# Second-layer attention heads: constant fills divided between the Vector and GpSimd engines, and new step windows for the row-maxima work

A Trainium2 kernel in raw Bass, reviewed for correctness before it was run.

## The reference

~~~python
import numpy as np
import jax
import jax.numpy as jnp
def _softmax(x, axis=-1):
    return jax.nn.softmax(x, axis=axis)
def _gelu(x):
    return jax.nn.gelu(x, approximate=True)
def _silu(x):
    return jax.nn.silu(x)
def _sigmoid(x):
    return jax.nn.sigmoid(x)
def _layernorm(x, axis=-1, eps=1e-05):
    m = jnp.mean(x, axis=axis, keepdims=True)
    v = jnp.var(x, axis=axis, keepdims=True)
    return (x - m) / jnp.sqrt(v + eps)
def _scatter_add(tgt, idx, src, axis=0):
    return tgt.at[idx].add(src)
def _segment_sum(src, seg, n):
    return jax.ops.segment_sum(src, seg, n)
kernel_name = 'mk_macaron_d2_jaxref_r8_6fb5b3'
def setup_inputs(seed: int=0):
    np.random.seed(seed)
    _w = jnp.asarray
    def _L0_attn_setup():
        import math
        import jax, jax.numpy as jnp
        import numpy as np
        B, S, E, H = (1, 256, 256, 16)
        QL, KL = (192, 64)
        DN, DR, DV = (128, 64, 128)
        DQ = DN + DR
        ROPE_BASE = 10000.0
        EPS = 1e-06
        def _rope_cache(seq_len):
            inv_freq = 1.0 / ROPE_BASE ** (np.arange(0, DR, 2, dtype=np.float32) / DR)
            t = np.arange(seq_len, dtype=np.float32)
            freqs = np.outer(t, inv_freq)
            emb = np.concatenate([freqs, freqs], axis=-1)
            return (jnp.asarray(np.cos(emb)), jnp.asarray(np.sin(emb)))
        def _rmsnorm(x, w):
            return x * jax.lax.rsqrt(jnp.mean(x * x, axis=-1, keepdims=True) + EPS) * w
        def _apply_rope(x, cos, sin):
            b, s, h, d = x.shape
            xr = x.reshape(b, s, h, d // 2, 2)
            x = jnp.concatenate([xr[..., 0], xr[..., 1]], axis=-1)
            rot = jnp.concatenate([-x[..., d // 2:], x[..., :d // 2]], axis=-1)
            return x * cos[None, :, None, :] + rot * sin[None, :, None, :]
        key = jax.random.key(seed)
        ks = jax.random.split(key, 8)
        w = lambda k, shape, fan_in: jax.random.normal(k, shape, jnp.float32) / math.sqrt(fan_in)
        return {'x': jax.random.normal(ks[0], (B, S, E), jnp.float32), 'w_q_a': w(ks[1], (E, QL), E), 'q_a_ln': jnp.ones((QL,), jnp.float32), 'w_q_b': w(ks[2], (QL, H * DQ), QL), 'w_kv_a': w(ks[3], (E, KL + DR), E), 'kv_a_ln': jnp.ones((KL,), jnp.float32), 'w_kv_b': w(ks[4], (KL, H * (DN + DV)), KL), 'w_out': w(ks[5], (H * DV, E), H * DV)}
    _L0_attn_in = _L0_attn_setup()
    def _L0_ffn_setup():
        import jax, jax.numpy as jnp
        import numpy as np
        B, S, D = (4, 512, 256)
        DFF = 4 * D
        CAPACITY = 0.125
        K = int(CAPACITY * S)
        key = jax.random.key(seed)
        ks = jax.random.split(key, 8)
        sc = 1.0 / np.sqrt(D)
        return {'x': jax.random.normal(ks[0], (B, S, D), dtype=jnp.float32), 'W_r': jax.random.normal(ks[1], (D, 1), dtype=jnp.float32) * sc, 'b_r': jnp.zeros((1,), dtype=jnp.float32), 'W1': jax.random.normal(ks[2], (D, DFF), dtype=jnp.float32) * sc, 'b1': jnp.zeros((DFF,), dtype=jnp.float32), 'W2': jax.random.normal(ks[3], (DFF, D), dtype=jnp.float32) * (1.0 / np.sqrt(DFF)), 'b2': jnp.zeros((D,), dtype=jnp.float32), 'position_ids': jnp.arange(B * S, dtype=jnp.int64 if jax.config.jax_enable_x64 else jnp.int32).reshape(B, S), 'cache_position': jnp.arange(S, dtype=jnp.int64 if jax.config.jax_enable_x64 else jnp.int32)}
    _L0_ffn_in = _L0_ffn_setup()
    def _L1_attn_setup():
        import math
        import jax, jax.numpy as jnp
        import numpy as np
        N_HEADS = 16
        ROPE_BASE = 10000.0
        def _rope(x):
            B, H, S, D = x.shape
            half = D // 2
            inv_freq = 1.0 / ROPE_BASE ** (jnp.arange(half, dtype=jnp.float32) / half)
            ang = jnp.arange(S, dtype=jnp.float32)[:, None] * inv_freq[None, :]
            cos, sin = (jnp.cos(ang), jnp.sin(ang))
            x1 = x[..., 0::2]
            x2 = x[..., 1::2]
            o1 = x1 * cos - x2 * sin
            o2 = x1 * sin + x2 * cos
            return jnp.stack([o1, o2], axis=-1).reshape(B, H, S, D)
        key = jax.random.key(seed)
        ks = jax.random.split(key, 5)
        B, S, E = (2, 256, 256)
        scale = 1.0 / math.sqrt(E)
        return {'x': jax.random.normal(ks[0], (B, S, E), dtype=jnp.float32), 'Wq': jax.random.normal(ks[1], (E, E), dtype=jnp.float32) * scale, 'Wk': jax.random.normal(ks[2], (E, E), dtype=jnp.float32) * scale, 'Wv': jax.random.normal(ks[3], (E, E), dtype=jnp.float32) * scale, 'Wo': jax.random.normal(ks[4], (E, E), dtype=jnp.float32) * scale}
    _L1_attn_in = _L1_attn_setup()
    def _L1_ffn_setup():
        import math
        import jax, jax.numpy as jnp
        import numpy as np
        DIM = 256
        RANK = 8
        B, T = (4, 512)
        def _orthogonal(key, n):
            a = jax.random.normal(key, (n, n), dtype=jnp.float32)
            q, r = jnp.linalg.qr(a)
            q = q * jnp.sign(jnp.diagonal(r))[None, :]
            return q
        key = jax.random.key(seed)
        kx, kf = jax.random.split(key)
        x = jax.random.normal(kx, (B, T, DIM), dtype=jnp.float32)
        fkeys = jax.random.split(kf, RANK)
        factors = jnp.stack([_orthogonal(fkeys[r], DIM) * (r + 1) ** (-0.5) for r in range(RANK)])
        bias = jnp.zeros((DIM,), dtype=jnp.float32)
        return {'x': x, 'factors': factors, 'bias': bias}
    _L1_ffn_in = _L1_ffn_setup()
    _d = {'L0_attn_x': _L0_attn_in['x'], 'L0_attn_w_q_a': _L0_attn_in['w_q_a'], 'L0_attn_q_a_ln': _L0_attn_in['q_a_ln'], 'L0_attn_w_q_b': _L0_attn_in['w_q_b'], 'L0_attn_w_kv_a': _L0_attn_in['w_kv_a'], 'L0_attn_kv_a_ln': _L0_attn_in['kv_a_ln'], 'L0_attn_w_kv_b': _L0_attn_in['w_kv_b'], 'L0_attn_w_out': _L0_attn_in['w_out'], 'L0_ffn_W_r': _L0_ffn_in['W_r'], 'L0_ffn_b_r': _L0_ffn_in['b_r'], 'L0_ffn_W1': _L0_ffn_in['W1'], 'L0_ffn_b1': _L0_ffn_in['b1'], 'L0_ffn_W2': _L0_ffn_in['W2'], 'L0_ffn_b2': _L0_ffn_in['b2'], 'L0_ffn_position_ids': _L0_ffn_in['position_ids'], 'L0_ffn_cache_position': _L0_ffn_in['cache_position'], 'L1_attn_Wq': _L1_attn_in['Wq'], 'L1_attn_Wk': _L1_attn_in['Wk'], 'L1_attn_Wv': _L1_attn_in['Wv'], 'L1_attn_Wo': _L1_attn_in['Wo'], 'L1_ffn_factors': _L1_ffn_in['factors'], 'L1_ffn_bias': _L1_ffn_in['bias']}
    _x0 = _d['L0_attn_x']
    _d['L0_attn_x'] = jax.random.normal(jax.random.fold_in(jax.random.key(seed), 1), (1, 2048, 256), dtype=_x0.dtype)
    del _x0
    return _d
def reference(L0_attn_x, L0_attn_w_q_a, L0_attn_q_a_ln, L0_attn_w_q_b, L0_attn_w_kv_a, L0_attn_kv_a_ln, L0_attn_w_kv_b, L0_attn_w_out, L0_ffn_W_r, L0_ffn_b_r, L0_ffn_W1, L0_ffn_b1, L0_ffn_W2, L0_ffn_b2, L0_ffn_position_ids, L0_ffn_cache_position, L1_attn_Wq, L1_attn_Wk, L1_attn_Wv, L1_attn_Wo, L1_ffn_factors, L1_ffn_bias):
    def _L0_attn_ref(x, w_q_a, q_a_ln, w_q_b, w_kv_a, kv_a_ln, w_kv_b, w_out):
        import math
        import jax, jax.numpy as jnp
        import numpy as np
        B, S, E, H = (1, 256, 256, 16)
        QL, KL = (192, 64)
        DN, DR, DV = (128, 64, 128)
        DQ = DN + DR
        ROPE_BASE = 10000.0
        EPS = 1e-06
        def _rope_cache(seq_len):
            inv_freq = 1.0 / ROPE_BASE ** (np.arange(0, DR, 2, dtype=np.float32) / DR)
            t = np.arange(seq_len, dtype=np.float32)
            freqs = np.outer(t, inv_freq)
            emb = np.concatenate([freqs, freqs], axis=-1)
            return (jnp.asarray(np.cos(emb)), jnp.asarray(np.sin(emb)))
        def _rmsnorm(x, w):
            return x * jax.lax.rsqrt(jnp.mean(x * x, axis=-1, keepdims=True) + EPS) * w
        def _apply_rope(x, cos, sin):
            b, s, h, d = x.shape
            xr = x.reshape(b, s, h, d // 2, 2)
            x = jnp.concatenate([xr[..., 0], xr[..., 1]], axis=-1)
            rot = jnp.concatenate([-x[..., d // 2:], x[..., :d // 2]], axis=-1)
            return x * cos[None, :, None, :] + rot * sin[None, :, None, :]
        b, s, _ = x.shape
        q = (_rmsnorm(x @ w_q_a, q_a_ln) @ w_q_b).reshape(b, s, H, DQ)
        q_nope, q_pe = (q[..., :DN], q[..., DN:])
        ckv = x @ w_kv_a
        c_kv, k_pe = (ckv[..., :KL], ckv[..., KL:])
        kv = (_rmsnorm(c_kv, kv_a_ln) @ w_kv_b).reshape(b, s, H, DN + DV)
        k_nope, v = (kv[..., :DN], kv[..., DN:])
        cos, sin = _rope_cache(s)
        q_pe = _apply_rope(q_pe, cos, sin)
        k_pe = _apply_rope(k_pe.reshape(b, s, 1, DR), cos, sin)
        qf = jnp.concatenate([q_nope, q_pe], axis=-1)
        kf = jnp.concatenate([k_nope, jnp.broadcast_to(k_pe, (b, s, H, DR))], axis=-1)
        scale = 1.0 / math.sqrt(DQ)
        scores = jnp.einsum('bqhd,bkhd->bhqk', qf, kf) * scale
        mask = jnp.tril(jnp.ones((s, s), dtype=bool))
        scores = jnp.where(mask[None, None], scores, jnp.finfo(scores.dtype).min)
        p = jax.nn.softmax(scores, axis=-1)
        o = jnp.einsum('bhqk,bkhd->bqhd', p, v).reshape(b, s, H * DV)
        return o @ w_out
    def _L0_ffn_ref(x, W_r, b_r, W1, b1, W2, b2, position_ids, cache_position):
        import jax, jax.numpy as jnp
        import numpy as np
        B, S, D = (4, 512, 256)
        DFF = 4 * D
        CAPACITY = 0.125
        K = int(CAPACITY * S)
        b, s, d = x.shape
        weights = jnp.einsum('bsd,do->bso', x, W_r).squeeze(-1) + b_r
        topk_vals, topk_idx = jax.lax.top_k(weights, K)
        threshold = topk_vals[:, -1]
        sel_mask = weights > threshold[:, None]
        xg = jnp.take_along_axis(x, topk_idx[..., None], axis=1)
        h = jax.nn.gelu(jnp.einsum('bkd,df->bkf', xg, W1) + b1)
        blk = jnp.einsum('bkf,fd->bkd', h, W2) + b2
        gate = (topk_vals > threshold[:, None]).astype(x.dtype)
        wg = jnp.take_along_axis(weights, topk_idx, axis=1)
        vals = blk * (wg * gate)[..., None]
        bidx = jnp.arange(b)[:, None]
        processed = jnp.zeros_like(x).at[bidx, topk_idx].add(vals)
        return processed + x * (~sel_mask)[..., None].astype(x.dtype)
    def _L1_attn_ref(x, Wq, Wk, Wv, Wo):
        import math
        import jax, jax.numpy as jnp
        import numpy as np
        N_HEADS = 16
        ROPE_BASE = 10000.0
        def _rope(x):
            B, H, S, D = x.shape
            half = D // 2
            inv_freq = 1.0 / ROPE_BASE ** (jnp.arange(half, dtype=jnp.float32) / half)
            ang = jnp.arange(S, dtype=jnp.float32)[:, None] * inv_freq[None, :]
            cos, sin = (jnp.cos(ang), jnp.sin(ang))
            x1 = x[..., 0::2]
            x2 = x[..., 1::2]
            o1 = x1 * cos - x2 * sin
            o2 = x1 * sin + x2 * cos
            return jnp.stack([o1, o2], axis=-1).reshape(B, H, S, D)
        B, S, E = x.shape
        H = N_HEADS
        D = E // H
        attn_scale = 1.0 / math.sqrt(E)
        def proj(W):
            return (x @ W.T).reshape(B, S, H, D).transpose(0, 2, 1, 3)
        q = _rope(proj(Wq))
        k = _rope(proj(Wk))
        v = proj(Wv)
        scores = jnp.einsum('bhsd,bhtd->bhst', q, k) * attn_scale
        causal = jnp.triu(jnp.ones((S, S), dtype=bool), k=1)
        scores = jnp.where(causal, -jnp.inf, scores)
        probs = jax.nn.softmax(scores, axis=-1)
        out = jnp.einsum('bhst,bhtd->bhsd', probs, v)
        out = out.transpose(0, 2, 1, 3).reshape(B, S, E)
        return out @ Wo.T
    def _L1_ffn_ref(x, factors, bias):
        import math
        import jax, jax.numpy as jnp
        import numpy as np
        DIM = 256
        RANK = 8
        B, T = (4, 512)
        def _orthogonal(key, n):
            a = jax.random.normal(key, (n, n), dtype=jnp.float32)
            q, r = jnp.linalg.qr(a)
            q = q * jnp.sign(jnp.diagonal(r))[None, :]
            return q
        rank = factors.shape[0]
        mixed = jnp.einsum('btd,rde->bte', x, factors)
        mixed = mixed / math.sqrt(rank) + bias
        return mixed
    x = L0_attn_x
    x = x + 0.5 * _L0_ffn_ref(_layernorm(x, axis=-1), L0_ffn_W_r, L0_ffn_b_r, L0_ffn_W1, L0_ffn_b1, L0_ffn_W2, L0_ffn_b2, L0_ffn_position_ids, L0_ffn_cache_position)
    x = x + _L0_attn_ref(_layernorm(x, axis=-1), L0_attn_w_q_a, L0_attn_q_a_ln, L0_attn_w_q_b, L0_attn_w_kv_a, L0_attn_kv_a_ln, L0_attn_w_kv_b, L0_attn_w_out)
    x = x + 0.5 * _L0_ffn_ref(_layernorm(x, axis=-1), L0_ffn_W_r, L0_ffn_b_r, L0_ffn_W1, L0_ffn_b1, L0_ffn_W2, L0_ffn_b2, L0_ffn_position_ids, L0_ffn_cache_position)
    x = x + 0.5 * _L1_ffn_ref(_layernorm(x, axis=-1), L1_ffn_factors, L1_ffn_bias)
    x = x + _L1_attn_ref(_layernorm(x, axis=-1), L1_attn_Wq, L1_attn_Wk, L1_attn_Wv, L1_attn_Wo)
    x = x + 0.5 * _L1_ffn_ref(_layernorm(x, axis=-1), L1_ffn_factors, L1_ffn_bias)
    return x
_drawn_inputs = setup_inputs
def setup_inputs(seed=0):
    import zlib
    import numpy as np
    out = dict(_drawn_inputs(seed))
    spreads = {'L0_attn_q_a_ln': (1.0, 0.542),
     'L0_attn_kv_a_ln': (1.0, 0.549),
     'L0_ffn_b1': (0.0, 0.412),
     'L0_ffn_b2': (0.0, 0.338),
     'L1_ffn_bias': (0.0, 0.1)}
    factors = {'L1_attn_Wq': 6.16, 'L1_attn_Wk': 5.503}
    for name, (base, spread) in spreads.items():
        noise = np.random.default_rng([zlib.crc32(name.encode()), seed]).standard_normal(out[name].shape)
        drawn = base * np.exp(spread * noise) if base else spread * noise
        out[name] = jnp.asarray(drawn.astype(out[name].dtype))
    for name, factor in factors.items():
        out[name] = (out[name] * factor).astype(out[name].dtype)
    return out
~~~

## The kernel before

This version passed the check below.

Parts that the change does not touch are left out, as marked.

~~~python
import numpy as np
from contextlib import ExitStack
import concourse.bass as bass
from concourse import mybir
F32 = mybir.dt.float32
F32R = mybir.dt.float32r
BF16 = mybir.dt.bfloat16
ALU = mybir.AluOpType
ACT = mybir.ActivationFunctionType
AX = mybir.AxisListType
P = 128
TOKENS = 2048
DIM = 256
NT = TOKENS // P
ND = DIM // P
CH = 512
NCH = TOKENS // CH
TPC = CH // P
DFF = 1024
NF = DFF // P
CAPACITY = 64
H0 = 16
QL, KL = 192, 64
DN, DR, DV = 128, 64, 128
DQ = DN + DR
SCALE0 = 1.0 / float(np.sqrt(DQ))
RMS_EPS = 1e-6
PAIRS = H0 // 2
KT_PER_PAIR = sum(TPC * (j + 1) for j in range(NCH))
H1, D1 = 16, 16
SCALE1 = 1.0 / float(np.sqrt(DIM))
GROUP = 4
NG = H1 // GROUP
SLOT = 64
RANK = 8
LN_EPS = 1e-5
MASKED = -1e30
# ... lines 38 to 61 left out
class Core:
# ... lines 63 to 79 left out
    def sb(self, name, shape, dt, ctx=None):
        return (ctx or self.ctx).enter_context(self.nc.sbuf_tensor(name, shape, dt))
    def sem(self, name):
        s = self.nc.alloc_semaphore(name)
# ... lines 84 to 194 left out
def routed_ffn_stage(core, tag, first=False):
    nc, inp, x = core.nc, core.inp, core.x
    with ExitStack() as ctx:
# ... lines 198 to 213 left out
        bank = [ctx.enter_context(nc.psum_tensor(f"{tag}_bank{i}", [P, CH], F32)) for i in range(8)]
# ... lines 215 to 375 left out
def mixed_ffn_stage(core, tag, out=None):
    nc, x, inp = core.nc, core.x, core.inp
    with ExitStack() as ctx:
# ... lines 379 to 383 left out
        bank = [ctx.enter_context(nc.psum_tensor(f"{tag}_bank{i}", [P, CH], F32)) for i in range(8)]
# ... lines 385 to 387 left out
        with nc.Block() as block:
            @block.gpsimd
            def _(pool):
                if first:
                    for r in range(1, RANK):
                        pool.wait_ge(factors_loaded, 16 * RANK)
                        earlier = factors[:, 0] if r == 1 else core.mixed[:]
                        if r > 1:
                            pool.wait_ge(summed, r - 1)
                        nc.gpsimd.tensor_tensor(core.mixed[:], earlier, factors[:, r], ALU.add).then_inc(summed, 1)
            @block.vector
            def _(dve):
# ... lines 400 to 463 left out
def latent_projections(core, qa_t, key_hi, key_lo, latent):
    nc, inp = core.nc, core.inp
    W = QL + KL + DR
    with ExitStack() as ctx:
# ... lines 468 to 477 left out
        bank = [ctx.enter_context(nc.psum_tensor(f"latp_bank{i}", [P, CH], F32)) for i in range(8)]
# ... lines 479 to 482 left out
        with nc.Block() as block:
# ... lines 484 to 491 left out
            def _(dve):
# ... lines 493 to 524 left out
                for c in range(NCH):
                    cols = slice(c * CH, (c + 1) * CH)
                    dve.wait_ge(s["q_copied"], c + 1)
                    nc.vector.tensor_tensor(qa_t.lo[:, cols], bank[4 + c][:], qa_t.hi[:, cols].bitcast(F32), ALU.subtract)\
                      .then_inc(s["q_low_done"], 1)
                for c in range(NCH):
                    cols = slice(c * CH, (c + 1) * CH)
                    dve.wait_ge(s["q_copied_2"], c + 1)
                    nc.vector.tensor_tensor(qa_t.rest[64:P, cols], bank[c][0:64, :], qa_t.rest[0:64, cols].bitcast(F32), ALU.subtract)\
                      .then_inc(s["q_low_done"], 1)
                dve.wait_ge(s["q_low_done"], 2 * NCH)
            @block.scalar
            def _(act):
# ... lines 538 to 551 left out
                for c in range(NCH):
                    act.wait_ge(s["q_turned"], c + 1)
                    nc.scalar.activation(qa_t.hi[:, c * CH:(c + 1) * CH], bank[4 + c][:], ACT.Copy).then_inc(s["q_copied"], 1)
                for c in range(NCH):
                    act.wait_ge(s["q_turned_2"], c + 1)
# ... lines 557 to 589 left out
STEPS_BEFORE = [sum(key_tiles(i) for i in range(j)) for j in range(NCH)]
# ... lines 591 to 593 left out
LATENT_MAXIMA_STEPS = [(-11.0, -2.0), (0.2, 2.9), (4.2, 10.8), (12.2, 22.6)]
LATENT_QUERY_STEPS = [(-21.0, -18.0), (-15.0, -12.0), (-6.0, -2.5), (8.6, 10.4)]
SUMS_STEPS = (0.6, 1.0, 1.5, 2.0, 2.5)
SPREAD_AFTER = (0.5, 0.5, 0.5, 0.5)
WEIGHT_STEPS = (-26.0, -24.5, -23.0, 5.9)
QUERY_AFTER = (0.5, 0.9, 1.7)
LATENT_LAG = 2
PROB_SLOTS = 8
# ... lines 602 to 655 left out
LATENT_PROLOGUE = [event for step, _, event in latent_preparation() if step < 0]
LATENT_EPILOGUE = ([("values", -1, key_tiles(NCH - 1) - LATENT_LAG + i) for i in range(LATENT_LAG)] + [("drain", -1)]
                   + [(kind + out, -1) for kind in ("sums", "turn_sums", "spread_inverse") for out in ("", "_out")]
                   + [("project" + out, -1, n) for n in range(2) for out in ("", "_out")])
ON_SIDE = ("turn_q_weights", "turn_kv_weights", "fold_query", "fold_out", "query", "spread")
LATENT_SIDE_PER_PAIR = sum(event[0] in ON_SIDE for _, _, event in latent_preparation())
LATENT_SIDE_BEFORE = sum(event[0] in ON_SIDE for event in LATENT_PROLOGUE)
# ... lines 663 to 678 left out
def latent_heads(core, qa_t, key_hi, key_lo, latent):
# ... lines 680 to 683 left out
    QW, KVW = 2 * DQ, 2 * (DN + DV)
    with ExitStack() as ctx:
# ... lines 686 to 709 left out
        score_bank = [ctx.enter_context(nc.psum_tensor(f"lath_score{i}", [P, CH], F32)) for i in range(3)]
        max_bank = [ctx.enter_context(nc.psum_tensor(f"lath_max{i}", [P, CH], F32)) for i in range(2)]
        out_bank = ctx.enter_context(nc.psum_tensor("lath_out", [P, CH], F32))
        end_bank = ctx.enter_context(nc.psum_tensor("lath_end", [P, CH], F32))
        side_bank = ctx.enter_context(nc.psum_tensor("lath_side", [P, CH], F32))
# ... lines 715 to 755 left out
        with nc.Block() as block:
# ... lines 757 to 773 left out
            def _(pe):
                def run(events, pair):
                    for kind, *a in events:
# ... lines 777 to 825 left out
                        elif kind == "query":
# ... lines 827 to 830 left out
                            products = ((w_hi, qa_t.hi), (w_hi, qa_t.lo), (w_lo, qa_t.hi), (w_rest_hi, qa_t.rest), (w_rest_lo, qa_t.rest))
                            for k, (w, q) in enumerate(products):
                                mm = nc.tensor.matmul(side_bank[:], w[:, h, :], q[:, cols], start=(k == 0), stop=(k == len(products) - 1))
                            mm.then_inc(s["side_done"], 1)
# ... lines 835 to 889 left out
            def _(act):
# ... lines 891 to 894 left out
                def run(events, pair):
                    for kind, *a in events:
# ... lines 897 to 921 left out
                        elif kind == "query_out":
                            n, h, use = a
                            wait(act, s["query_lo_done"], 2 * chunk(pair, n) + h)
                            copy_side(pair, use, query[:], slice(0, CH)).then_inc(s["side_free"], 1)
                        elif kind == "split":
                            n, h = a
                            wait(act, s["query_whole"], 2 * chunk(pair, n) + h + 1)
                            nc.scalar.activation(query_hi[:, n % NCH, h, :], query[:], ACT.Copy).then_inc(s["query_hi_done"], 1)
                        elif kind == "turn_q_weights_out":
                            copy_side(pair, a[-1], q_w_t[:].rearrange("p h r -> p (h r)"), slice(0, 2 * QL)).then_inc(s["side_free"], 1)
                            wait(act, s["weights_split"], 2 * (pair + a[0] // NCH))
                            for k, rows in enumerate((P, QL - P)):
                                rotated = raw_q[0:rows, k, :].rearrange("p (h c) -> p h c", h=2)[:, :, DN:DQ]
                                for odd in range(2):
# ... lines 936 to 955 left out
                pairs(act, run)
            @block.gpsimd
            def _(pool):
                def run(events, pair):
                    for kind, *a in events:
                        if kind == "values":
# ... lines 962 to 966 left out
                            if kt == (1 if nj else 0) and not (isinstance(pair, int) and chunk(pair, j) < 2):
                                wait(pool, s["end_done"], end_use(pair, j - 2, 0) + 1)
                            wait(pool, s["exp_done"], score_unit(pair, j, kt, 1) + 1)
                            if kt > (1 if nj else 0):
                                wait(pool, s["tiles_summed"], sums_unit(pair, KT_PER_PAIR * (j // NCH) + STEPS_BEFORE[nj] + kt - 1))
                            for h in range(2):
                                so_far = summed[:, j % 2, h, q0:CH]
                                if kt == 0:
                                    so_far = zero[:].broadcast_to([P, CH])
                                elif kt == 1 and nj:
                                    so_far = probs[:, prob_slot(j, 0), h, :]
                                last = nc.gpsimd.tensor_tensor(summed[:, j % 2, h, q0:CH], so_far, probs[:, prob_slot(j, kt), h, q0:CH], ALU.add)
                            last.then_inc(s["tiles_summed"], 1)
                        elif kind == "rotate":
                            n, h, use = a
                            r = 2 * chunk(pair, n) + h
                            pool.wait_ge(s["side_free"], side_use(pair, use) + 1)
                            nc.gpsimd.tensor_tensor(turn_a[:], query[:], rope[:, 0, (n % NCH) * CH:(n % NCH + 1) * CH],
                                                    ALU.mult).then_inc(s["cosine_done"], 1)
                            pool.wait_ge(s["cosine_done"], r + 1)
                            pool.wait_ge(s["sine_done"], 2 * r + 2)
                            nc.gpsimd.tensor_tensor(query[:], turn_a[:], turn_b[:], ALU.add).then_inc(s["query_whole"], 1)
                        elif kind == "split":
                            n, h = a
                            r = 2 * chunk(pair, n) + h
                            pool.wait_ge(s["query_hi_done"], r + 1)
                            nc.gpsimd.tensor_tensor(query_lo[:, n % NCH, h, :], query[:], query_hi[:, n % NCH, h, :].bitcast(F32),
                                                    ALU.subtract).then_inc(s["query_lo_done"], 1)
                pool.wait_ge(s["tables_loaded"], 16)
                pool.wait_ge(s["vector_constants"], 1)
                pairs(pool, run)
            @block.vector
            def _(dve):
                def run(events, pair):
                    for kind, *a in events:
# ... lines 1002 to 1027 left out
                        elif kind == "rotate":
# ... lines 1029 to 1031 left out
                            wait(dve, s["query_whole"], 2 * chunk(pair, n) + h)
                            nc.vector.tensor_tensor(turn_b[64:96], query[96:P], rope[96:P, 1, cols], ALU.mult).then_inc(s["sine_done"], 1)
                            nc.vector.tensor_tensor(turn_b[96:P], query[64:96], rope[64:96, 1, cols], ALU.mult).then_inc(s["sine_done"], 1)
                        elif kind == "split_weights_low":
                            wait(dve, s["weights_high_done"], pair + a[0] // NCH + 1)
# ... lines 1037 to 1076 left out
def attention_projections(core, qk, v, w_o_t):
    nc, inp = core.nc, core.inp
    with ExitStack() as ctx:
# ... lines 1080 to 1083 left out
        w_qkv_t = sb("w_qkv_t", [P, ND, 3 * DIM])
        rope = sb("rope", [P, 2, NT, D1])
        by_cos, by_sin = sb("by_cos", [P, 2, 2 * DIM]), sb("by_sin", [P, 2, 2 * DIM])
        bank = [ctx.enter_context(nc.psum_tensor(f"attp_bank{i}", [P, CH], F32)) for i in range(8)]
        norm = Norm(core, ctx, "attn", xn, xn_t, bank[:4])
        names = "weights_loaded rope_loaded weights_turned weights_copied qk_done v_done products_done rotated v_copied".split()
        s = {n: core.sem(f"attp_{n}") for n in names}
        with nc.Block() as block:
            @block.sync
            def _(sp):
                for m, name in enumerate(("Wq", "Wk", "Wv", "Wo")):
                    sp.dma_start(raw[:, m], inp[f"L1_attn_{name}"].rearrange("(k p) d -> p k d", p=P)).then_inc(s["weights_loaded"], 16)
                sp.dma_start(rope[:], inp["c_rope1_token"]).then_inc(s["rope_loaded"], 16)
            @block.vector
            def _(dve):
# ... lines 1099 to 1101 left out
                for t in range(NT):
                    dve.wait_ge(s["qk_done"], t + 1)
                    if t >= 2:
                        dve.wait_ge(s["rotated"], 2 * (t - 1))
                    scores = bank[4 + t % 2][:].rearrange("p (h c) -> p h c", c=D1)
                    for out, table in ((by_cos, 0), (by_sin, 1)):
                        last = nc.vector.tensor_tensor(out[:, t % 2, :].rearrange("p (h c) -> p h c", c=D1), scores,
                                                       rope[:, table, t, :].unsqueeze(1).broadcast_to([P, heads, D1]), ALU.mult)
                    last.then_inc(s["products_done"], 1)
            @block.gpsimd
            def _(pool):
                for t in range(NT):
                    pool.wait_ge(s["products_done"], t + 1)
                    a, b = by_cos[:, t % 2, :], by_sin[:, t % 2, :]
                    nc.gpsimd.tensor_tensor(qk[:, t, 0:2 * DIM:2], a[:, 0:2 * DIM:2], b[:, 1:2 * DIM:2], ALU.subtract).then_inc(s["rotated"], 1)
                    nc.gpsimd.tensor_tensor(qk[:, t, 1:2 * DIM:2], b[:, 0:2 * DIM:2], a[:, 1:2 * DIM:2], ALU.add).then_inc(s["rotated"], 1)
                pool.wait_ge(s["rotated"], 2 * NT)
            @block.scalar
            def _(act):
# ... lines 1121 to 1125 left out
                for t in range(NT):
                    act.wait_ge(s["v_done"], t + 1)
                    nc.scalar.activation(v[:, t, :], bank[6 + t % 2][:, 0:DIM], ACT.Copy).then_inc(s["v_copied"], 1)
                act.wait_ge(s["v_copied"], NT)
            @block.tensor
            def _(pe):
# ... lines 1132 to 1136 left out
                                                       raw[:, m, e, k * P:(k + 1) * P], core.ident)
                    last.then_inc(s["weights_turned"], 1)
                norm.tensor(pe)
                pe.wait_ge(s["weights_copied"], 4)
                for t in range(NT):
                    norm.turn.wait_chunk(pe, t // TPC)
                    if t >= 2:
                        pe.wait_ge(s["products_done"], t - 1)
                    for k in range(ND):
                        last = nc.tensor.matmul(bank[4 + t % 2][:], xn_t[:, k, t * P:(t + 1) * P], w_qkv_t[:, k, 0:2 * DIM],
                                                start=(k == 0), stop=(k == ND - 1))
                    last.then_inc(s["qk_done"], 1)
                    if t >= 2:
                        pe.wait_ge(s["v_copied"], t - 1)
                    for k in range(ND):
                        last = nc.tensor.matmul(bank[6 + t % 2][:, 0:DIM], xn_t[:, k, t * P:(t + 1) * P], w_qkv_t[:, k, 2 * DIM:3 * DIM],
                                                start=(k == 0), stop=(k == ND - 1))
                    last.then_inc(s["v_done"], 1)
    core.end_step()
LAG = 3
FINISH_AT = 3.0
MAXIMA_STEPS = [(-11.0, -8.9), (-7.0, -0.8), (0.5, 8.6), (10.4, 22.8)]
TURN_STEPS = (1.0, 0.6, 0.2, 0.5, 0.4, 0.2)
def preparation(j):
    start, end = MAXIMA_STEPS[j]
    units = [[("maxima", j, h, i, kc) for i in range(TPC) for kc in range(j + 1)] for h in range(GROUP)]
    main = units[0] + units[1] + [("shift", j, 0)] + units[2] + units[3] + [("shift", j, 1)]
    each = (end - start) / len(main)
    out = [(start - 3, ("split", j)), (start + 2.2, ("split_values", j))]
    out += [(start + n * each, event) for n, event in enumerate(main)]
    def turn(step, kind, pair):
        halves = 1 if kind == "turn_keys" else 2
        return [[(step, (kind, j, pair))] + [(step + 0.24 * (n + 1), ("place", kind, j, pair, n)) for n in range(halves)]]
    middle = (start + end) / 2
    turns = turn(start - TURN_STEPS[0], "turn_keys", 0) + turn(start - TURN_STEPS[1], "turn_queries", 0)
    turns += turn(start + TURN_STEPS[2] * (middle - start), "turn_keys", 1) + turn(start + TURN_STEPS[3] * (middle - start), "turn_queries", 1)
    turns += turn(middle + TURN_STEPS[4], "turn_shifted", 0) + turn(end + TURN_STEPS[5], "turn_shifted", 1)
    return out, turns
def placed_events():
    placed = []
    for j in range(NCH):
        alone, turns = preparation(j)
        placed += [(step, j, [(step, event)]) for step, event in alone] + [(turn[0][0], j, turn) for turn in turns]
# ... lines 1180 to 1189 left out
def attention_schedule(first, last):
# ... lines 1191 to 1198 left out
    for j in range(NCH):
        for kt in range(key_tiles(j)):
            follow = (j, kt - LAG) if kt >= LAG else (j - 1, key_tiles((j - 1) % NCH) - LAG + kt)
            atoms = [[("scores", j, kt, h)] for h in range(GROUP)]
            if not (first and j == 0 and kt < LAG):
                for half in range(2):
                    atoms[2 * half + 1].append(("values", *follow, half))
                if kt == LAG - 1:
                    atoms[3].append(("drain", j - 1))
            for n, atom in enumerate(atoms):
                events += atom
                while placed and placed[0][0] < STEPS_BEFORE[j] + kt + (n + 1) / len(atoms):
# ... lines 1211 to 1215 left out
ATTENTION_EPILOGUE = ([("values", -1, key_tiles(NCH - 1) - LAG + i, half) for i in range(LAG) for half in range(2)]
                      + [("drain", -1), ("finish", -1)])
VECTOR_PLACES = (0, 1)
SIDE_PER_GROUP = 7 * NCH
SIDE_BEFORE = sum(e[0].startswith("turn") for e in attention_prologue()) - 1
# ... lines 1221 to 1238 left out
def attention_heads(core, qk, v, attended):
    nc = core.nc
    prologue, _, uses = with_side_uses(attention_prologue(), -SIDE_BEFORE, {})
    first, _, uses = with_side_uses(attention_schedule(True, False), 1, uses)
    uses = {(kind, j - NCH, pair): use - SIDE_PER_GROUP for (kind, j, pair), use in uses.items()}
    middle, _, _ = with_side_uses(attention_schedule(False, False), 0, uses)
    final, side_end, _ = with_side_uses(attention_schedule(False, True), 0, uses)
    epilogue, _, _ = with_side_uses(ATTENTION_EPILOGUE, side_end - SIDE_PER_GROUP, {})
    with ExitStack() as ctx:
        def sb(name, shape, dt=F32):
            return core.sb(f"atth_{name}", shape, dt, ctx)
        q_slot, k_slot = sb("q_slot", [P, 2, TPC, GROUP, SLOT]), sb("k_slot", [P, 2, TPC, GROUP, SLOT])
        v_one = sb("v_one", [P, NT, GROUP, 32])
        key = sb("key", [P, 2, TOKENS], F32R)
        query = sb("query", [P, NCH, GROUP, CH], F32R)
        maxima = sb("maxima", [P, GROUP, TPC, NCH])
        row_max = sb("row_max", [P, GROUP, TPC])
        probs = sb("probs", [P, 4, GROUP, CH])
        out_t = sb("out_t", [P, CH])
        inverse = sb("inverse", [P, TPC, GROUP])
        score_bank = [ctx.enter_context(nc.psum_tensor(f"atth_score{i}", [P, CH], F32)) for i in range(3)]
        max_bank = [ctx.enter_context(nc.psum_tensor(f"atth_max{i}", [P, CH], F32)) for i in range(3)]
        out_bank = ctx.enter_context(nc.psum_tensor("atth_out", [P, CH], F32))
        side_bank = ctx.enter_context(nc.psum_tensor("atth_side", [P, CH], F32))
        names = ("constants_ready zeroed q_high_done q_low_done q_copied k_high_done k_low_done k_copied v_copied"
                 " side_done side_free maxima_done maxima_taken row_max_done"
                 " shift_high_done shift_ready scores_done exp_done values_done drained inverse_ready").split()
        s = {n: core.sem(f"atth_{n}") for n in names}
        def groups(engine, run):
            run(prologue, 0)
            run(first, 0)
            with engine.Fori(1, NG - 1) as group:
                run(middle, group)
            run(final, NG - 1)
            run(epilogue, NG)
        def chunk(group, j):
            return group * NCH + j
        def side_use(group, local):
            return group * SIDE_PER_GROUP + SIDE_BEFORE + local
        def step_unit(group, j, kt):
            return group * KT_PER_PAIR + KT_PER_PAIR * (j // NCH) + STEPS_BEFORE[j % NCH] + kt
        def score_unit(group, j, kt, h):
            return step_unit(group, j, kt) * GROUP + h
        def maxima_unit(group, j, h, i, kc):
            return step_unit(group, j, 0) * GROUP + (h * TPC + i) * (j % NCH + 1) + kc
        def maxima_place(j, h, i, kc):
# ... lines 1285 to 1287 left out
        def group_columns(group, j, base=0):
            start = (group + j // NCH) * (GROUP * D1) + base
            return slice(start, start + GROUP * D1) if isinstance(start, int) else bass.ds(start, GROUP * D1)
        def tiles(j):
            return slice(TPC * (j % NCH), TPC * (j % NCH) + TPC)
        def part(slot, j, n):
            return slot[:, j % 2, :, :, n * D1:(n + 1) * D1]
        def by_head(tensor, j, columns):
            return tensor[:, tiles(j), columns].rearrange("p t (h c) -> p t h c", c=D1)
        def rows_of(n):
            return slice(64 * n, 64 * n + 64)
        def placed_by_vector(place):
            kind, j, pair, n, _ = place
            return j % NCH in VECTOR_PLACES and (n == 1 or kind == "turn_keys")
        def place(engine, group, what, copy):
            kind, j, pair, n, local = what
            wait(engine, s["side_done"], side_use(group, local) + 1)
            if kind == "turn_keys":
                copy(key[:, pair, (j % NCH) * CH:(j % NCH + 1) * CH], side_bank[:]).then_inc(s["side_free"], 2)
            else:
                copy(query[rows_of(n), j % NCH, 2 * pair + n, :], side_bank[rows_of(n), :]).then_inc(s["side_free"], 1)
        with nc.Block() as block:
            @block.vector
            def _(dve):
                nc.vector.memset(q_slot[:], 0.0).then_inc(s["constants_ready"], 1)
                nc.vector.memset(k_slot[:, :, :, :, 3 * D1:SLOT], 0.0)
                nc.vector.memset(v_one[:, :, :, D1:32], 0.0)
                for h in range(GROUP):
                    last = nc.vector.memset(query[rows_of(1 - h % 2), :, h, :].bitcast(F32), 0.0)
                last.then_inc(s["constants_ready"], 1)
                dve.wait_ge(s["constants_ready"], 2)
                nc.vector.memset(k_slot[:, :, :, :, 3 * D1:3 * D1 + 2], 1.0)
                nc.vector.memset(v_one[:, :, :, D1:D1 + 1], 1.0).then_inc(s["constants_ready"], 1)
                def run(events, group):
                    for kind, *a in events:
                        if kind == "split":
                            j, before = a
                            if before is not None:
                                wait(dve, s["side_done"], side_use(group, before) + 1)
                            nc.vector.memset(q_slot[:, j % 2, :, :, 3 * D1:3 * D1 + 2], 0.0).then_inc(s["zeroed"], 1)
                        elif kind == "place" and placed_by_vector(a):
                            place(dve, group, a, nc.vector.tensor_copy)
                        elif kind == "maxima":
                            j, h, i, kc, turned = a
                            m = maxima_unit(group, j, h, i, kc)
                            nj = j % NCH
                            width = (i + 1) * P if kc == nj else CH
                            wait(dve, s["maxima_done"], m + 1)
                            nc.vector.reduce_max(maxima[:, h, i, kc:kc + 1], max_bank[maxima_place(j, h, i, kc) % 3][:, 0:width], AX.X)\
                              .then_inc(s["maxima_taken"], 1)
                        elif kind == "shift":
                            j, pair = a
                            nj, n = j % NCH, 2 * chunk(group, j) + pair
                            heads = slice(2 * pair, 2 * pair + 2)
                            wait(dve, s["maxima_taken"], maxima_unit(group, j, 2 * pair + 1, TPC - 1, nj) + 1)
                            nc.vector.reduce_max(row_max[:, heads, :], maxima[:, heads, :, 0:nj + 1], AX.X).then_inc(s["row_max_done"], 1)
                            wait(dve, s["row_max_done"], n + 1)
                            high, low = (q_slot[:, j % 2, :, heads, 3 * D1 + c].rearrange("p t h -> p h t") for c in range(2))
                            nc.vector.tensor_scalar(high.bitcast(F32R), row_max[:, heads, :], -1.0, None, ALU.mult).then_inc(s["shift_high_done"], 1)
                            wait(dve, s["shift_high_done"], n + 1)
                            nc.vector.scalar_tensor_tensor(low, row_max[:, heads, :], -1.0, high, ALU.mult, ALU.subtract).then_inc(s["shift_ready"], 1)
                        elif kind == "finish":
                            j, local = a
                            wait(dve, s["side_done"], side_use(group, local) + 1)
                            ended = side_bank[:].rearrange("p (t h c) -> p t h c", t=TPC, h=GROUP)
                            nc.vector.reciprocal(inverse[:], ended[:, :, :, D1]).then_inc(s["inverse_ready"], 1)
                            wait(dve, s["inverse_ready"], chunk(group, j) + 1)
                            nc.vector.tensor_tensor(by_head(attended, j, group_columns(group, j)), ended[:, :, :, 0:D1],
                                                    inverse[:].unsqueeze(3).broadcast_to([P, TPC, GROUP, D1]),
                                                    ALU.mult).then_inc(s["side_free"], 2)
                groups(dve, run)
            @block.gpsimd
            def _(pool):
                def run(events, group):
                    for kind, *a in events:
                        if kind == "split":
                            j, _ = a
                            n = chunk(group, j)
                            wait(pool, s["q_high_done"], n + 1)
                            nc.gpsimd.tensor_tensor(part(q_slot, j, 2), by_head(qk, j, group_columns(group, j)), part(q_slot, j, 0),
                                                    ALU.subtract).then_inc(s["q_low_done"], 1)
                            wait(pool, s["k_high_done"], n + 1)
                            nc.gpsimd.tensor_tensor(part(k_slot, j, 1), by_head(qk, j, group_columns(group, j, DIM)), part(k_slot, j, 0),
                                                    ALU.subtract).then_inc(s["k_low_done"], 1)
                groups(pool, run)
            @block.scalar
            def _(act):
                act.wait_ge(s["constants_ready"], 3)
                def run(events, group):
                    for kind, *a in events:
                        if kind == "split":
                            j, before = a
                            if before is not None:
                                wait(act, s["side_done"], side_use(group, before) + 1)
                            n = chunk(group, j)
                            nc.scalar.activation(part(q_slot, j, 0).bitcast(F32R), by_head(qk, j, group_columns(group, j)), ACT.Copy)\
                              .then_inc(s["q_high_done"], 1)
                            nc.scalar.activation(part(k_slot, j, 0).bitcast(F32R), by_head(qk, j, group_columns(group, j, DIM)), ACT.Copy)\
                              .then_inc(s["k_high_done"], 1)
                            wait(act, s["q_high_done"], n + 1)
                            nc.scalar.activation(part(q_slot, j, 1), part(q_slot, j, 0), ACT.Copy).then_inc(s["q_copied"], 1)
                            wait(act, s["k_high_done"], n + 1)
                            nc.scalar.activation(part(k_slot, j, 2), part(k_slot, j, 0), ACT.Copy).then_inc(s["k_copied"], 1)
                        elif kind == "split_values":
                            j, = a
                            if j >= NCH or not isinstance(group, int) or group > 0:
                                wait(act, s["values_done"], step_unit(group, j - j % NCH - 1, TPC * (j % NCH) + TPC - 1) + 1)
                            nc.scalar.activation(v_one[:, tiles(j), :, 0:D1], by_head(v, j, group_columns(group, j)), ACT.Copy)\
                              .then_inc(s["v_copied"], 1)
                        elif kind == "place" and not placed_by_vector(a):
                            place(act, group, a, lambda to, of: nc.scalar.activation(to, of, ACT.Copy))
# ... lines 1399 to 1411 left out
            def _(pe):
# ... lines 1413 to 1417 left out
                def run(events, group):
                    for kind, *a in events:
                        if kind.startswith("turn") or kind == "finish":
                            wait(pe, s["side_free"], side_use(group, a[-1]) * 2)
                        if kind == "turn_keys":
                            j, pair, local = a
                            wait(pe, s["k_low_done"], chunk(group, j) + 1)
                            wait(pe, s["k_copied"], chunk(group, j) + 1)
                            turn(k_slot, j, pair)
                        elif kind == "turn_queries":
                            j, pair, local = a
                            wait(pe, s["q_low_done"], chunk(group, j) + 1)
                            wait(pe, s["q_copied"], chunk(group, j) + 1)
                            wait(pe, s["zeroed"], chunk(group, j) + 1)
                            turn(q_slot, j, pair)
                        elif kind == "turn_shifted":
                            j, pair, local = a
                            wait(pe, s["shift_ready"], 2 * chunk(group, j) + pair + 1)
                            turn(q_slot, j, pair)
                        elif kind == "maxima":
                            j, h, i, kc, turned = a
# ... lines 1439 to 1444 left out
                            bank = max_bank[maxima_place(j, h, i, kc) % 3]
                            mm = nc.tensor.matmul(bank[:, 0:width], query[:, j % NCH, h, i * P:(i + 1) * P],
                                                  key[:, h // 2, kc * CH:kc * CH + width], start=True, stop=(kc < nj))
                            if kc == nj:
                                mm = nc.tensor.matmul(bank[:, width - P:width], core.ident_b, core.mask_qk, start=False, stop=True)
                            mm.then_inc(s["maxima_done"], 1)
                        elif kind == "scores":
# ... lines 1452 to 1459 left out
                            mm = nc.tensor.matmul(bank[:, q0:CH], key[:, h // 2, kt * P:(kt + 1) * P],
                                                  query[:, j % NCH, h, q0:CH], start=True, stop=(diagonal < 0))
                            if diagonal >= 0:
                                mm = nc.tensor.matmul(bank[:, q0:q0 + P], core.ident_b, core.mask_kq, start=False, stop=True)
                            mm.then_inc(s["scores_done"], 1)
                        elif kind == "values":
                            j, kt, half = a
                            nj = j % NCH
                            q0 = max(kt - TPC * nj, 0) * P
                            wait(pe, s["exp_done"], score_unit(group, j, kt, 2 * half + 1) + 1)
                            if kt % TPC == 0 and kt // TPC == nj and half == 0:
                                wait(pe, s["v_copied"], chunk(group, j) + 1)
                            if kt == 0 and half == 0:
                                wait(pe, s["drained"], chunk(group, j))
                            for h in (2 * half, 2 * half + 1):
                                mm = nc.tensor.matmul(out_bank[32 * h:32 * h + 32, q0:CH], v_one[:, kt, h, :],
                                                      probs[:, kt % 4, h, q0:CH],
                                                      start=(kt == 0), stop=(kt == key_tiles(nj) - 1))
                            if half:
                                mm.then_inc(s["values_done"], 1)
                        elif kind == "finish":
                            j, local = a
                            wait(pe, s["drained"], chunk(group, j) + 1)
                            for i in range(TPC):
                                last = nc.tensor.transpose(side_bank[:, i * P:(i + 1) * P], out_t[:, i * P:(i + 1) * P], core.ident)
                            last.then_inc(s["side_done"], 1)
                pe.wait_ge(s["constants_ready"], 3)
                groups(pe, run)
    core.end_step()
def attention_output(core, attended, w_o_t):
    nc, x = core.nc, core.x
    with ExitStack() as ctx:
        attended_t = core.sb("atto_attended_t", [P, ND, TOKENS], F32, ctx)
        bank = [ctx.enter_context(nc.psum_tensor(f"atto_bank{i}", [P, CH], F32)) for i in range(8)]
        turn = Turn(core, "atto", attended, attended_t, bank[:4], source_complete=True)
        projected, added = core.sem("atto_projected"), core.sem("atto_added")
        with nc.Block() as block:
            @block.vector
            def _(dve):
                turn.vector(dve)
                for b in range(NT // 2):
                    dve.wait_ge(projected, b + 1)
                    pair = x[:, 2 * b:2 * b + 2, :]
                    nc.vector.tensor_tensor(pair, bank[4 + b % 4][:].rearrange("p (t d) -> p t d", d=DIM), pair, ALU.add).then_inc(added, 1)
                dve.wait_ge(added, NT // 2)
            @block.scalar
            def _(act):
                turn.scalar(act)
# ... lines 1508 to 1530 left out
_INS = ['L0_attn_x', 'L0_attn_w_q_a', 'L0_attn_q_a_ln', 'L0_attn_w_q_b', 'L0_attn_w_kv_a', 'L0_attn_kv_a_ln',
        'L0_attn_w_kv_b', 'L0_attn_w_out', 'L0_ffn_W_r', 'L0_ffn_b_r', 'L0_ffn_W1', 'L0_ffn_b1', 'L0_ffn_W2',
        'L0_ffn_b2', 'L1_attn_Wq', 'L1_attn_Wk', 'L1_attn_Wv', 'L1_attn_Wo', 'L1_ffn_factors', 'L1_ffn_bias']
def kernel(**inputs):
# ... lines 1535 to 1539 left out
    aps = {name: nc.dram_tensor(f"in_{name}", a.shape, mybir.dt.from_np(a.dtype), kind="ExternalInput").ap()
           for name, a in arrays.items()}
    out = nc.dram_tensor("out", (1, TOKENS, DIM), F32, kind="ExternalOutput").ap()
# ... lines 1543 to 1546 left out
~~~

## The change

The attention-heads stage opened with a long run of Vector memsets that held up ScalarE and TensorE. The change shortens that run. The Vector engine clears only the tail columns of the query and key slots and the first chunk of `query`, while GpSimd fills the constant columns of `v_one` and the unused halves of the other three `query` chunks. `MAXIMA_STEPS` is retuned so that the row-maxima work for chunks 1 to 3 spreads more evenly over the score steps.

~~~diff
--- before.py
+++ after.py
@@ -1154,9 +1154,9 @@
                     last.then_inc(s["v_done"], 1)
     core.end_step()
 LAG = 3
 FINISH_AT = 3.0
-MAXIMA_STEPS = [(-11.0, -8.9), (-7.0, -0.8), (0.5, 8.6), (10.4, 22.8)]
+MAXIMA_STEPS = [(-11.0, -8.9), (-6.9, -0.3), (0.0, 9.5), (10.4, 22.45)]
 TURN_STEPS = (1.0, 0.6, 0.2, 0.5, 0.4, 0.2)
 def preparation(j):
     start, end = MAXIMA_STEPS[j]
     units = [[("maxima", j, h, i, kc) for i in range(TPC) for kc in range(j + 1)] for h in range(GROUP)]
@@ -1259,9 +1259,9 @@
         score_bank = [ctx.enter_context(nc.psum_tensor(f"atth_score{i}", [P, CH], F32)) for i in range(3)]
         max_bank = [ctx.enter_context(nc.psum_tensor(f"atth_max{i}", [P, CH], F32)) for i in range(3)]
         out_bank = ctx.enter_context(nc.psum_tensor("atth_out", [P, CH], F32))
         side_bank = ctx.enter_context(nc.psum_tensor("atth_side", [P, CH], F32))
-        names = ("constants_ready zeroed q_high_done q_low_done q_copied k_high_done k_low_done k_copied v_copied"
+        names = ("constants_ready zeroed_by_pool zeroed q_high_done q_low_done q_copied k_high_done k_low_done k_copied v_copied"
                  " side_done side_free maxima_done maxima_taken row_max_done"
                  " shift_high_done shift_ready scores_done exp_done values_done drained inverse_ready").split()
         s = {n: core.sem(f"atth_{n}") for n in names}
         def groups(engine, run):
@@ -1308,17 +1308,15 @@
                 copy(query[rows_of(n), j % NCH, 2 * pair + n, :], side_bank[rows_of(n), :]).then_inc(s["side_free"], 1)
         with nc.Block() as block:
             @block.vector
             def _(dve):
-                nc.vector.memset(q_slot[:], 0.0).then_inc(s["constants_ready"], 1)
-                nc.vector.memset(k_slot[:, :, :, :, 3 * D1:SLOT], 0.0)
-                nc.vector.memset(v_one[:, :, :, D1:32], 0.0)
+                nc.vector.memset(q_slot[:, :, :, :, 3 * D1:SLOT], 0.0)
+                nc.vector.memset(k_slot[:, :, :, :, 3 * D1:SLOT], 0.0).then_inc(s["constants_ready"], 1)
+                dve.wait_ge(s["constants_ready"], 1)
+                nc.vector.memset(k_slot[:, :, :, :, 3 * D1:3 * D1 + 2], 1.0)
                 for h in range(GROUP):
-                    last = nc.vector.memset(query[rows_of(1 - h % 2), :, h, :].bitcast(F32), 0.0)
+                    last = nc.vector.memset(query[rows_of(1 - h % 2), 0, h, :].bitcast(F32), 0.0)
                 last.then_inc(s["constants_ready"], 1)
-                dve.wait_ge(s["constants_ready"], 2)
-                nc.vector.memset(k_slot[:, :, :, :, 3 * D1:3 * D1 + 2], 1.0)
-                nc.vector.memset(v_one[:, :, :, D1:D1 + 1], 1.0).then_inc(s["constants_ready"], 1)
                 def run(events, group):
                     for kind, *a in events:
                         if kind == "split":
                             j, before = a
@@ -1368,12 +1366,19 @@
                                                     ALU.subtract).then_inc(s["q_low_done"], 1)
                             wait(pool, s["k_high_done"], n + 1)
                             nc.gpsimd.tensor_tensor(part(k_slot, j, 1), by_head(qk, j, group_columns(group, j, DIM)), part(k_slot, j, 0),
                                                     ALU.subtract).then_inc(s["k_low_done"], 1)
+                nc.gpsimd.memset(v_one[:, :, :, D1:32], 0.0).then_inc(s["zeroed_by_pool"], 1)
+                pool.wait_ge(s["zeroed_by_pool"], 1)
+                nc.gpsimd.memset(v_one[:, :, :, D1:D1 + 1], 1.0).then_inc(s["zeroed_by_pool"], 1)
+                for n, h in enumerate((0, 2, 1, 3)):
+                    pool.wait_ge(s["zeroed_by_pool"], n + 2)
+                    nc.gpsimd.memset(query[rows_of(1 - h % 2), 1:NCH, h, :].bitcast(F32), 0.0).then_inc(s["zeroed_by_pool"], 1)
+                pool.wait_ge(s["zeroed_by_pool"], 6)
                 groups(pool, run)
             @block.scalar
             def _(act):
-                act.wait_ge(s["constants_ready"], 3)
+                act.wait_ge(s["constants_ready"], 2)
                 def run(events, group):
                     for kind, *a in events:
                         if kind == "split":
                             j, before = a
@@ -1482,9 +1487,9 @@
                             wait(pe, s["drained"], chunk(group, j) + 1)
                             for i in range(TPC):
                                 last = nc.tensor.transpose(side_bank[:, i * P:(i + 1) * P], out_t[:, i * P:(i + 1) * P], core.ident)
                             last.then_inc(s["side_done"], 1)
-                pe.wait_ge(s["constants_ready"], 3)
+                pe.wait_ge(s["constants_ready"], 2)
                 groups(pe, run)
     core.end_step()
 def attention_output(core, attended, w_o_t):
     nc, x = core.nc, core.x
~~~

## The check

The check is the build for the chip, then a run in the instruction-level simulator with its race detector on. The run must end, and the outputs must be finite and agree with the reference within bounds. The ways it can end:

A. it passes
B. a data race: two accesses to the same memory (SBUF, PSUM or DRAM) that nothing orders, a PSUM bank conflict among them
C. a semaphore race: a wait that different increments can meet, or an increment or clear that is not ordered with a wait and can change what the wait sees
D. deadlock or hang: instructions wait on each other for ever, whether the build finds the cycle, the simulator stops, or the run times out
E. NaN or inf turns up in an output or on the way
F. wrong values: finite, but they differ from the reference by more than the check allows
G. a read of memory that was never written or still holds another tile's data, or an access out of bounds
H. the build refuses the kernel: no space, an operand or instruction that the hardware rules do not allow, or a check of the builder such as low-precision accumulation
I. the chip stops the program with an error

## The review, before the run

**Fills on GpSimd.** Pool now writes `v_one[:, :, :, D1:32]`, its ones column, and `query[rows_of(1 - h % 2), 1:NCH, h, :]`. TensorE reads both, yet it waits only for `constants_ready` at 2, which says nothing about Pool. The order comes through another path. Pool passes `pool.wait_ge(s["zeroed_by_pool"], 6)` before `groups(pool, run)`. TensorE's first slot transpose waits for `k_low_done` at `chunk + 1`, which Pool increments only inside `run`. Every maxima, scores and values matmul comes later in TensorE's stream. Closed.

**Counts.** `zeroed_by_pool` goes to 1 (zeros) and 2 (ones). The loop then waits for 2, 3, 4, 5 and increments to 3, 4, 5, 6, and the final wait is 6. Pool is the only incrementer and waits out each fill before the next. The Trainium skill's GPSIMD Engine Reference says consecutive Pool instructions do not synchronise the cores, and the wait between zeros and ones in `v_one` is there. `constants_ready` now reaches 2, and both outside waits were lowered from 3 to 2.

**Vector fills.** The `q_slot` tail memset has no increment, but the `k_slot` memset behind it does, and `dve.wait_ge(s["constants_ready"], 1)` follows. The ones in `k_slot` and the later split memset of `q_slot[..., 48:50]` are therefore ordered. Relying on a later Vector increment to cover an earlier Vector write was already done for `k_slot` in the passing version.

**Uninitialised reads.** `q_slot` columns 0:48 are no longer cleared. Parts 0 and 1 (0:32) come from ScalarE and part 2 (32:48) from Pool, for all tiles and heads of the chunk. `turn_queries` waits for `q_low_done`, `q_copied` and `zeroed`. Columns 48:64 are cleared on both parities. `query` zero halves: chunk 0 on Vector, chunks 1 to 3 on Pool, all four heads. Complete.

**Overlapping writers.** ScalarE writes `v_one` columns 0:16 and Pool 16:32, so they are disjoint. `place` writes `rows_of(n)` for head `2 * pair + n`, and the fills write the other 64 partitions.

**Earlier owners of the memory.** Pool now writes SBUF at block entry without a wait. Vector did that before, and `sp.dma_start(raw...)` does so in the projections, so the step boundary must already cover all engines. `end_step` is not shown.

**New windows.** Scores for chunks 0 to 3 begin at steps 0, 4, 12, 24. Preparation ends at -8.9, -0.3, 9.5 and 22.45, with the last shifted turn 0.2 later, so all finish in time. Maxima stay in chunk order (-0.3 before 0.0, 9.5 before 10.4), as `maxima_unit` needs. Key chunk 1 is overwritten from -7.9, after the previous group reads tiles 4 to 7 in -12 to -8. Chunk 2 is overwritten from -1.0, after -8 to -4. `split_values` falls at -4.7 and 2.2, after the values it displaces. The `q_slot` parity is free: chunk 3 splits at 7.4, and chunk 1's last turn is at -0.1.

That last turn now precedes step 0 while its places fall at 0.14 and 0.38. The carried `uses` dictionary covers places across a group boundary, and `SIDE_BEFORE` is computed from the prologue.

**Least trust.** `turn_shifted` of chunk 2, pair 1 starts at 9.7 with places at 9.94 and 10.18. `turn_queries` of chunk 3 starts at 9.8 with places at 10.04 and 10.28. They share `side_bank`, and ScalarE does all four places. In plain step order ScalarE would wait on the second turn before freeing the first, which is a deadlock. A delay of the whole second turn would put its places at 10.42 and 10.66, around the first maxima at 10.4, and could also block.

`placed_events` keeps each turn and its places in one list, which points to handling of such clashes in the omitted lines. The old windows clashed too (-0.6 to -0.12 against -0.5) and passed, though there one of the two shifted places was on Vector. This is the one suspicion no shown line fully closes.

Numerics are unchanged: same constants, same products.

Chances: A 77%, B 5%, C 2%, D 10%, E 1%, F 2%, G 1%, H 2%, I 0%.

Forecast: A

## The result

The version deadlocked.

~~~text
DeadlockException: Deadlock detected!
simulate(): machine quiescent with 23 timeline(s) still parked — deadlock:
  core 0 I-11563: parked on SemWait { wait: SyncWait { sync_type: semaphore, id: 112, ant_name: Some("atth_maxima_done"), wait_mode: sem_ge_imm, wait_value: Some(97), wait_reg: None }, receive_overhead_ns: 7 }
  core 0 I-11565: parked on DeviceAcquire { device: Engine { engine: DVE, component: WAIT_STAGE }, role: OTHER, parts: DeviceParts { mask: 65535, mode: 0 } }
  core 0 I-11567: parked on DeviceAcquire { device: Engine { engine: DVE, component: WAIT_STAGE }, role: OTHER, parts: DeviceParts { mask: 65535, mode: 0 } }
  core 0 I-11569: parked on DeviceAcquire { device: Engine { engine: DVE, component: WAIT_STAGE }, role: OTHER, parts: DeviceParts { mask: 65535, mode: 0 } }
  core 0 I-11571: parked on DeviceAcquire { device: Engine { engine: DVE, component: WAIT_STAGE }, role: OTHER, parts: DeviceParts { mask: 65535, mode: 0 } }
  core 0 I-11573: parked on DeviceAcquire { device: Engine { engine: DVE, component: WAIT_STAGE }, role: OTHER, parts: DeviceParts { mask: 65535, mode: 0 } }
  core 0 I-11575: parked on DeviceAcquire { device: Engine { engine: DVE, component: WAIT_STAGE }, role: OTHER, parts: DeviceParts { mask: 65535, mode: 0 } }
  core 0 I-11577: parked on DeviceAcquire { device: Engine { engine: DVE, component: WAIT_STAGE }, role: OTHER, parts: DeviceParts { mask: 65535, mode: 0 } }
  core 0 I-11579: parked on DeviceAcquire { device: Engine { engine: DVE, component: WAIT_STAGE }, role: OTHER, parts: DeviceParts { mask: 65535, mode: 0 } }
  core 0 I-11587: parked on DeviceAcquire { device: Engine { engine: DVE, component: ISSUE_QUEUE }, role: OTHER, parts: DeviceParts { mask: 65535, mode: 0 } }
  core 0 I-13026: parked on SemWait { wait: SyncWait { sync_type: semaphore, id: 103, ant_name: Some("atth_q_high_done"), wait_mode: sem_ge_imm, wait_value: Some(5), wait_reg: None }, receive_overhead_ns: 35 }
  core 0 I-13028: parked on DeviceAcquire { device: Engine { engine: Pool, component: WAIT_STAGE }, role: OTHER, parts: DeviceParts { mask: 65535, mode: 0 } }
  core 0 I-13030: parked on DeviceAcquire { device: Engine { engine: Pool, component: WAIT_STAGE }, role: OTHER, parts: DeviceParts { mask: 65535, mode: 0 } }
  core 0 I-13032: parked on DeviceAcquire { device: Engine { engine: Pool, component: WAIT_STAGE }, role: OTHER, parts: DeviceParts { mask: 65535, mode: 0 } }
  core 0 I-13034: parked on DeviceAcquire { device: Engine { engine: Pool, component: WAIT_ST
~~~

## The repair

A later version passed the same check. Against the failing version:

~~~diff
--- before.py
+++ after.py
@@ -1148,20 +1148,20 @@
                     last.then_inc(s["qk_done"], 1)
                     if t >= 2:
                         pe.wait_ge(s["v_copied"], t - 1)
                     for k in range(ND):
                         last = nc.tensor.matmul(bank[6 + t % 2][:, 0:DIM], xn_t[:, k, t * P:(t + 1) * P], w_qkv_t[:, k, 2 * DIM:3 * DIM],
                                                 start=(k == 0), stop=(k == ND - 1))
                     last.then_inc(s["v_done"], 1)
     core.end_step()
 LAG = 3
-FINISH_AT = 3.0
-MAXIMA_STEPS = [(-11.0, -8.9), (-6.9, -0.3), (0.0, 9.5), (10.4, 22.45)]
+FINISH_AT = 3.25
+MAXIMA_STEPS = [(-11.0, -8.9), (-6.9, -0.8), (0.0, 8.6), (10.4, 22.8)]
 TURN_STEPS = (1.0, 0.6, 0.2, 0.5, 0.4, 0.2)
 def preparation(j):
     start, end = MAXIMA_STEPS[j]
     units = [[("maxima", j, h, i, kc) for i in range(TPC) for kc in range(j + 1)] for h in range(GROUP)]
     main = units[0] + units[1] + [("shift", j, 0)] + units[2] + units[3] + [("shift", j, 1)]
     each = (end - start) / len(main)
     out = [(start - 3, ("split", j)), (start + 2.2, ("split_values", j))]
     out += [(start + n * each, event) for n, event in enumerate(main)]
     def turn(step, kind, pair):
~~~

## Why

The stall comes from the third pair of `MAXIMA_STEPS`, `(0.0, 9.5)`. Its end moves the last turn of chunk 2 so that it overlaps the first `turn_queries` of chunk 3, and both use the one `side_bank`.

**Where the tool stopped.** `maxima_unit` numbers the maxima of group 0. With score steps starting at 0, 4, 12 and 24 and four heads, chunks 0 to 3 begin at units 0, 16, 48 and 96. DVE is parked on `atth_maxima_done` at 97, so it waits for unit 96, the first maxima matmul of chunk 3, which the list puts at step 10.4. Pool waits for `atth_q_high_done` at 5, the split of the next group's first chunk at step 26, so ScalarE has not completed that high copy. The printout breaks off before any TensorE or ScalarE row.

**What is left to block TensorE.** DVE is past all 48 maxima of chunk 2 and both its shifts. Pool is past the split of chunk 3. Among the shown lines, that points to the hand-over of `side_bank`.

**The clash.** `turn_shifted` for pair 1 starts at `end + TURN_STEPS[5]`: 9.7, with places at 9.94 and 10.18. `turn_queries` for chunk 3, pair 0 starts at 10.4 - 0.6 = 9.8, with places at 10.04 and 10.28. In the passing version `end` was 8.6, so the shifted turn ran from 8.8 to 9.28 and was clear of both `turn_keys` (9.4 to 9.64) and `turn_queries`.

**The cycle, in plain step order.**
- TensorE: `turn_shifted` (9.7), `turn_queries` (9.8), maxima of chunk 3 (10.4).
- ScalarE: shifted place 0 (9.94), query place 0 (10.04), shifted place 1 (10.18). All are on ScalarE, because `VECTOR_PLACES = (0, 1)` excludes chunks 2 and 3.

Let the shifted turn be side use u. `wait(pe, s["side_free"], side_use(group, a[-1]) * 2)` makes `turn_queries` wait for 2u + 2. In plain step order only shifted place 0 would have been added by then, which makes 2u + 1. The missing increment would be shifted place 1, which stands behind query place 0 on ScalarE in that order. That place waits for `side_done` at u + 2, which only `turn_queries` can supply. In plain step order, then, TensorE would never reach the maxima at 10.4, and DVE would park at 97.

**What is not settled.** `placed_events` is partly omitted and may delay clashing turns.
- A whole-turn delay would put the query places at 10.42 and 10.66, the second behind a later score atom than the maxima at 10.4. That could also stop DVE at 97.
- The repaired windows still start two turns at -0.6: `turn_shifted` of chunk 1, pair 1, and `turn_queries` of chunk 2, pair 0. They pass. One of those shifted places is Vector's, so the cycle among places alone does not arise.
- The ScalarE exponential lines are omitted too, and could move the instruction at which ScalarE stands.

**The repair.** Restoring chunk 2's end to 8.6 puts the shifted turn back at 8.8 to 9.28. This removes the overlap from the build-time order, so it cures this clash rather than hiding it. The starts -6.9 and 0.0 stay, and so do the GpSimd fills and both `constants_ready` waits, so none of them is enough by itself to cause the stall.

The ends -0.8 and 22.8 are not tied to this stall: chunk 1's last turn was already served, and chunk 3's end lies beyond it. Nothing shown ties `FINISH_AT = 3.25` to it. Restoring 8.6 alone is not run.

## On a chip

A chip would hang as well, because the order is fixed in each engine's instruction stream and the semaphore waits cannot be met. The Trainium skill's page on debugging hangs lists an unsatisfiable set of semaphore waits as a cause of hangs, and the execute would end in a timeout. This rests on that page and on the code; no chip run is shown.

## The review in hindsight

The review found the place and worked out a cycle for plain step order: "ScalarE would wait on the second turn before freeing the first, which is a deadlock." It then forecast A, with 10% for D.

Two steps talked it out of its own finding. The first was "which points to handling of such clashes in the omitted lines": a list that keeps a turn with its places does not show that overlaps are resolved. The second was "The old windows clashed too (-0.6 to -0.12 against -0.5) and passed". The sentence itself names the difference, that Vector did one of the two shifted places, and that difference removes the cycle among the places. The precedent therefore did not cover places that are all on ScalarE.

The delay case was left at "could also block" without counting score atoms. The shown loop of `attention_schedule` puts a place at 10.66 after a later score atom than maxima at 10.4, so neither reading considered was shown to be safe. That should have made D the forecast or close to it.

The checks of the GpSimd fills, the counts and the uninitialised reads were right, and the repair leaves that code unchanged.

## What to carry to other kernels

When a change retunes the step numbers of a static schedule, list every use of each shared single buffer as start, places and release, and look for intervals that now overlap. For each overlap, write out each engine's order and check that no engine must start serving the second use before it releases the first. A passing version with an overlap is a weak precedent when other engines do the releasing there, or do it in another order. A cycle worked out from shown lines should outweigh a guess about omitted ones.
